# A change to a kernel

A Trainium2 kernel in raw Bass. Each change is traced through the code before it is run; then its result is given, and at the end why.

## The inputs

From the reference program:

~~~python
kernel_name = 'mk_early_fusion_embed_d1_tok_img512_r4_c27e4c'
~~~

The reference program's inputs, by name, type and shape:

~~~text
x: float32 [64, 3, 224, 224]
x_txt: int32 [64, 77]
L0_tok_W: float32 [128, 2352]
L0_tok_b: float32 [128]
L0_tok_class_token: float32 [1, 128]
L0_tok_pos_embed: float32 [65, 128]
L0_txt_p: float32 [1]
L0_attn_Wl: float32 [16, 128, 128]
L0_attn_bl: float32 [16, 128]
L0_attn_Wq: float32 [16, 128, 32]
L0_attn_Wk: float32 [16, 128, 32]
L0_attn_Wv: float32 [16, 128, 32]
L0_attn_Wo: float32 [128, 512]
L0_attn_bo: float32 [128]
L0_ffn_gate_w: float32 [16, 128]
L0_ffn_re_w1: float32 [16, 128, 512]
L0_ffn_re_b1: float32 [16, 512]
L0_ffn_re_w2: float32 [16, 512, 128]
L0_ffn_re_b2: float32 [16, 128]
L0_ffn_se_w1: float32 [2, 128, 512]
L0_ffn_se_b1: float32 [2, 512]
L0_ffn_se_w2: float32 [2, 512, 128]
L0_ffn_se_b2: float32 [2, 128]
~~~

## The kernel

This version passes the check below. Parts that the changes do not touch are left out, as marked.

~~~python
import concourse.bass as bass
from concourse import mybir
from contextlib import ExitStack
F32 = mybir.dt.float32
BF16 = mybir.dt.bfloat16
I32 = mybir.dt.int32
U32 = mybir.dt.uint32
ALU = mybir.AluOpType
ACT = mybir.ActivationFunctionType
AX = mybir.AxisListType
IMAGES, CHANNELS, SIDE = 64, 3, 224
GRID, PATCH = 8, 28
D = 128
PATCHES = GRID * GRID
TEXT = 77
SEQ = 1 + PATCHES + TEXT
TOKENS = IMAGES * SEQ
# ... lines 18 to 24 left out
EXPERTS, SHARED, HIDDEN, TOPK = 16, 2, 512, 4
ALL_EXPERTS = EXPERTS + SHARED
FB = HIDDEN // 128
TILES = TOKENS // 128
PASS = 2 * 128
PASSES = -(-TOKENS // PASS)
PADDED = PASSES * PASS
DISPATCHED = PADDED // 128
STEPS = 6
SLOT_TILES = -(-(TOKENS * TOPK // 128 + EXPERTS) // STEPS) * STEPS
LISTED = SLOT_TILES + 4
EXPERT_ROWS = TILES * 128
# ... lines 37 to 43 left out
def build(nc, x, x_txt, tok_W, tok_b, tok_cls, tok_pos, txt_p, Wl, bl, Wq, Wk, Wv, Wo, bo,
          gate_w, re_w1, re_b1, re_w2, re_b2, se_w1, se_b1, se_w2, se_b2, out):
    ctx = ExitStack()
    with ctx:
        def sb(name, shape, dt=F32):
            return ctx.enter_context(nc.sbuf_tensor(name, shape, dt))
        def sem(name):
            return ctx.enter_context(nc.semaphore(name))
        bank = [ctx.enter_context(nc.psum_tensor(f"bank{i}", [128, 512], F32)) for i in range(8)]
        hT = sb("hT", [D, PADDED])
        xT = sb("xT", [D, TOKENS + 3 * SEQ])
        EW = 2 * HIDDEN + FB
        W_ELEMS = ALL_EXPERTS * EW
        patch_wT = xT[:, 5000:5000 + PATCH_STEPS * D].rearrange("r (k d) -> r k d", k=PATCH_STEPS)
        region = sb("region", [128, W_ELEMS])
        ident = sb("ident", [128, 128])
        identb = sb("identb", [128, 128], BF16)
        centre = sb("centre", [128, 128])
        mean_of = sb("mean_of", [128, 128])
        eps_col = sb("eps_col", [128, 1])
# ... lines 64 to 74 left out
        work = sb("work", [128, 9600])
# ... lines 76 to 84 left out
        assert o + HEADS * HD <= W_ELEMS
# ... lines 86 to 96 left out
        w_raw = hT[:, 0:CHANNELS * PATCH * PATCH]
        w_over = hT[:, CHANNELS * PATCH * PATCH:CHANNELS * PATCH * PATCH + 128]
        small = hT[:, 2560:2560 + 384]
# ... lines 100 to 102 left out
        late = work[:, 9600 - 400:9600]
# ... lines 104 to 135 left out
        def setup_pool(pool):
# ... lines 137 to 140 left out
            nc.gpsimd.memset(ident[:, :], 0.0).then_inc(pool_const, 1)
            pool.wait_ge(pool_const, 1)
            nc.gpsimd.affine_select(out=ident[:, :], in_=ident[:, :], compare_op=ALU.not_equal, fill=1.0,
                                    base=0, pattern=[[-1, 128]], channel_multiplier=1).then_inc(pool_const, 1)
            nc.gpsimd.memset(mean_of[:, :], 1.0 / D).then_inc(pool_const, 1)
            nc.gpsimd.memset(eps_col[:, :], LN_EPS).then_inc(pool_const, 1)
            pool.wait_ge(pool_const, 4)
            nc.gpsimd.tensor_copy(identb[:, :], ident[:, :]).then_inc(pool_const, 1)
            nc.gpsimd.tensor_tensor(centre[:, :], ident[:, :], mean_of[:, :], ALU.subtract).then_inc(pool_const, 1)
# ... lines 150 to 156 left out
        def setup_pe(pe):
# ... lines 158 to 160 left out
            for j in range(W_BANKS):
                for k in range(min(4, PATCH_STEPS - 4 * j)):
                    step = 4 * j + k
                    for q in range(4):
                        lo = q * PATCH * PATCH + step if q < 3 else step // 7 * PATCH * PATCH + PATCH_STEPS + step % 7
                        last = nc.tensor.matmul(bank[j][q * STRIP:(q + 1) * STRIP, k * 128:(k + 1) * 128],
                                                hT[:, lo:lo + (STRIP - 1) * PATCH + 1:PATCH], ident[:, :], start=True, stop=True)
                last.then_inc(setup_mm, 1)
            pe.wait_ge(dve_const, SETUP_ROWS)
            nc.tensor.transpose(bank[7][:, 0:65], pos_raw, ident[0:65, 0:65])
            nc.tensor.transpose(bank[7][:, 65:66], clsT_src, ident[0:1, 0:1])
            nc.tensor.transpose(bank[7][:, 66:67], poly_row[:, :], ident[0:1, 0:1]).then_inc(setup_mm, 1)
        def fold_pe(pe):
            pe.wait_ge(attnw_in, 160)
            nc.tensor.transpose(bank[7][:, 68:84], bl_raw, ident[0:HEADS, 0:HEADS])
            pe.wait_ge(ffnb_in, 80)
            nc.tensor.transpose(bank[7][:, 84:100], gate_raw, ident[0:EXPERTS, 0:EXPERTS])
            nc.tensor.transpose(bank[7][:, 100:172], b1_raw, ident[0:ALL_EXPERTS * FB, 0:ALL_EXPERTS * FB]).then_inc(setup_mm, 1)
# ... lines 179 to 183 left out
            for k in range(QUADS):
                last = nc.tensor.transpose(bank[4][:, k * 128:(k + 1) * 128], wo_sb[:, k * 128:(k + 1) * 128], ident[:, :])
# ... lines 186 to 201 left out
        def setup_dve_rows(dve):
# ... lines 203 to 205 left out
            n, done = 2, 2
            while n < D:
                dve.wait_ge(dve_const, done)
                nc.vector.tensor_tensor(poly_row[:, n:n + 1], poly_row[:, n // 2:n // 2 + 1],
                                        poly_row[:, n // 2:n // 2 + 1], ALU.mult).then_inc(dve_pow, 1)
                dve.wait_ge(dve_pow, done - 1)
                nc.vector.tensor_scalar(poly_row[:, n + 1:2 * n], poly_row[:, 1:n], poly_row[:, n:n + 1], None,
                                        ALU.mult).then_inc(dve_const, 1)
                n, done = 2 * n, done + 1
            dve.wait_ge(patchw_in, 64)
            nc.vector.tensor_tensor(clsT_src, cls_raw, pos_raw[0:1, :], ALU.mult).then_inc(dve_const, 1)
            nc.vector.memset(head_rows[:, :], 0.0).then_inc(dve_const, 1)
            dve.wait_ge(dve_const, done + 2)
            for h in range(QH):
                nc.vector.memset(head_rows[32 * h:32 * h + 32, h:h + 1], 1.0).then_inc(dve_const, 1)
            nc.vector.memset(hT[:, TOKENS:], 0.0).then_inc(dve_const, 1)
            assert done + 3 + QH == SETUP_ROWS, done
# ... lines 223 to 233 left out
        def fold_dve(dve):
# ... lines 235 to 247 left out
            nc.vector.tensor_tensor(out_b[:, :], bank[6][:, 0:1], bo_col[:, :], ALU.add).then_inc(fold_ev, 1)
# ... lines 249 to 252 left out
        def carve(n, parts=128):
            a = work[0:parts, wk[0]:wk[0] + n]
# ... lines 255 to 274 left out
        tree_bc = xT[0:TEXT, 0:IMAGES * TEXT].bitcast(BF16).rearrange("p (k b t) -> p k b t", k=2, t=TEXT)
# ... lines 276 to 286 left out
        def tree_rows_dve(dve):
# ... lines 288 to 296 left out
            link(nc.vector.tensor_scalar(step, push, 2.0, -1.0, ALU.mult, ALU.add))
            link(nc.vector.memset(qlen[:, 0:1], 2.0))
            link(nc.vector.tensor_tensor_scan(qlen[:, 1:], step[:, 1:], ones_row[:, 1:], 2.0, ALU.add, ALU.max))
            link(nc.vector.tensor_tensor_scan(pushes, push, push, 0.0, ALU.add, ALU.max))
            link(nc.vector.memset(tree_rows[:, 0:1, :], 0.0))
            link(nc.vector.scalar_tensor_tensor(tree_rows[:, 0, 1:], pushes[:, 0:TEXT - 1], 2.0, qlen[:, 0:TEXT - 1],
                                                ALU.mult, ALU.subtract))
# ... lines 304 to 308 left out
            link(nc.vector.tensor_scalar(tree_rows[:, 2, :], tree_rows[:, 3, :], -1.0, 1.0, ALU.mult, ALU.add))
# ... lines 310 to 312 left out
            link(nc.vector.tensor_tensor(tree_rows[:, 1, :], push, pushes, ALU.mult))
            link(nc.vector.tensor_scalar(tree_rows[:, 1, :], tree_rows[:, 1, :], -1.0, None, ALU.add))
            link(nc.vector.tensor_copy(tree_rows_b, tree_rows[:, 0:2, :]))
            assert n[0] == TREE_ROW, n[0]
        TREE_ROW = 21
        def tree_sp(sp):
# ... lines 319 to 321 left out
            for k in range(2):
                src = tree_dram[k:k + 1, :, :].rearrange("k b t -> k (b t)").to_broadcast([TEXT, IMAGES * TEXT])
                sp.dma_start(xT[0:TEXT, 0:IMAGES * TEXT].bitcast(BF16)[:, k * IMAGES * TEXT:(k + 1) * IMAGES * TEXT],
                             src).then_inc(tree_in, 16)
        def tree_pe(pe):
# ... lines 327 to 329 left out
            for k in range(4):
                last = nc.tensor.transpose(bank[0][0:TEXT, k * IMAGES:(k + 1) * IMAGES], tree_rows[:, k, :],
                                           ident[0:IMAGES, 0:IMAGES])
# ... lines 333 to 362 left out
        hT_img = hT[:, 0:TOKENS].rearrange("p (b s) -> p b s", s=SEQ)
        def tree_dve(dve):
# ... lines 365 to 376 left out
            def turn(i, more):
                for u in range(2):
                    b0 = i * (2 * HALF) + u * HALF
                    nc.vector.tensor_tensor(par_t[u][:, :, 0:TEXT], tree_bc[:, 0, bass.ds(b0, HALF), :],
                                            tree_cols[:, 1, bass.ds(b0, HALF)].unsqueeze(2).to_broadcast([TEXT, HALF, TEXT]),
                                            ALU.is_equal).then_inc(tree_start[u], 1)
                    nc.vector.tensor_tensor(seq_t[u][:, :, 0:TEXT], tree_bc[:, 1, bass.ds(b0, HALF), :],
                                            tree_cols[:, 0, bass.ds(b0, HALF)].unsqueeze(2).to_broadcast([TEXT, HALF, TEXT]),
                                            ALU.is_equal).then_inc(tree_start[u], 1)
                    nc.vector.tensor_copy(seq_t[u][:, :, TEXT:TEXT + 2], lr_cols[:, bass.ds(b0, HALF), :]).then_inc(tree_start[u], 1)
                for lv in range(TREE_LEVELS):
                    w = 2 << lv
                    for u in range(2):
                        dve.wait_ge(tree_mm[u], i * 7 + lv + 1)
                        if lv < TREE_LEVELS - 1:
                            src = bank[2 * u][0:TEXT, 0:HALF * (TEXT + w)].rearrange("p (b c) -> p b c", b=HALF)
                            nc.vector.tensor_copy(seq_t[u][:, :, 0:TEXT], src[:, :, 0:TEXT]).then_inc(tree_ev[u], 1)
                            nc.vector.tensor_copy(seq_t[u][:, :, TEXT + w:TEXT + 2 * w],
                                                  src[:, :, TEXT:TEXT + w]).then_inc(tree_ev[u], 1)
                        else:
                            src = bank[2 * u][0:TEXT, 0:HALF * w].rearrange("p (b c) -> p b c", b=HALF)
                            nc.vector.tensor_copy(seq_t[u][:, :, TEXT + w:TEXT + 2 * w], src).then_inc(tree_ev[u], 1)
                    if lv == 1:
                        spread_x(nc.vector, dve, i, 4)
                    if lv == 3:
                        patch_out(dve, i, 0)
                        if more:
                            spread_x(nc.vector, dve, i, PIECES)
                if more:
                    spread_x(nc.vector, dve, i, PIECES + 2)
                patch_out(dve, i, 1)
                for u in range(2):
                    dve.wait_ge(tree_mm[u], i * 7 + 7)
                    nc.vector.tensor_scalar(hT_img[:, bass.ds(i * (2 * HALF) + u * HALF, HALF), 1 + PATCHES:SEQ],
                                            bank[2 * u + 1][:, 0:HALF * TEXT].rearrange("p (b t) -> p b t", b=HALF),
                                            posc[:, 1:2], None, ALU.mult).then_inc(tree_h[u], 1)
            with dve.Fori(0, TURNS_1 - 1) as i:
                turn(i, True)
            turn(TURNS_1 - 1, False)
        def tree_act(act):
            spread_x(nc.scalar, act, 0, 1)
            def turn(i, more):
                for lv in range(TREE_LEVELS - 1):
                    for u in range(2):
                        act.wait_ge(tree_mm[u], i * 7 + lv + 1)
                        nc.scalar.copy(par_t[u][:, :, 0:TEXT],
                                       bank[2 * u + 1][0:TEXT, 0:HALF * TEXT].rearrange("p (b t) -> p b t", b=HALF)).then_inc(tree_pw[u], 1)
                    if lv in (0, 2):
                        spread_x(nc.scalar, act, i, 3 + lv)
                if more:
                    spread_x(nc.scalar, act, i, PIECES + 1)
            with act.Fori(0, TURNS_1 - 1) as i:
                turn(i, True)
            turn(TURNS_1 - 1, False)
        CHUNKS = IMAGES // CHUNK_IMAGES
        assert CHUNKS // 2 == TURNS_1
# ... lines 433 to 441 left out
        xk_at = [work[:, wk[0] + r * XK:wk[0] + (r + 1) * XK] for r in range(RING)]
        x_k = [a.rearrange("r (k n) -> r k n", k=KP) for a in xk_at]
        assert wk[0] + 3 * XK <= 9600 - 400
# ... lines 445 to 448 left out
        def spread_x(engine, eng, i, p):
# ... lines 450 to 455 left out
            else:
                engine.copy(x_k[n % RING][0:CHANNELS * STRIP, :, :], xv).then_inc(xk_act, 1)
# ... lines 458 to 507 left out
        def patch_dve(dve):
# ... lines 509 to 511 left out
            nc.vector.tensor_copy(hT_img[:, :, 0:1].rearrange("p b s -> p (b s)"),
                                  posc[:, 0:1].to_broadcast([D, IMAGES])).then_inc(cls_done, 1)
        def patch_out(dve, i, u):
            dve.wait_ge(piece_mm, i * PIECES + (RING + (u + 1) * (PIECES // 2)))
            nc.vector.scalar_tensor_tensor(
                hT_img[:, bass.ds(i * (2 * CHUNK_IMAGES) + u * CHUNK_IMAGES, CHUNK_IMAGES), 1:1 + PATCHES],
                bank[4 + u][:, 0:CP].rearrange("p (b t) -> p b t", b=CHUNK_IMAGES), patch_b[:, :],
                posT[:, 1:1 + PATCHES].unsqueeze(1).to_broadcast([D, CHUNK_IMAGES, PATCHES]),
                ALU.add, ALU.mult).then_inc(patch_ev[u], 1)
        cls_done = sem("cls_done")
        slot_rows = nc.dram_tensor("slot_rows", (SLOTS, ROW), F32, kind="Internal").ap()
        FT = 2048 // 128
        assert SLOTS // 128 >= EXPERTS * TILES + LISTED - TOKENS * TOPK // 128
        fill = region[:, 0:FT * ROW].rearrange("p (j c) -> p j c", c=ROW)
        fill_ready, fill_out = sem("fill_ready"), sem("fill_out")
        SPARE = 128 * FT
        def fill_pool(pool):
            pool.wait_ge(piece_mm, RING + PIECES * TURNS_1)
            nc.gpsimd.memset(fill, 0.0).then_inc(fill_ready, 1)
            pool.wait_ge(fill_ready, 1)
            nc.gpsimd.iota(fill.bitcast(I32)[:, :, D], pattern=[[1, FT]], base=ASSIGNED,
                           channel_multiplier=FT).then_inc(fill_ready, 1)
        def fill_sp(sp):
            sp.wait_ge(fill_ready, 2)
            rows = slot_rows[0:SLOTS, :].rearrange("(f p j) c -> f p j c", p=128, j=FT)
# ... lines 537 to 624 stand in the diff
        xs = carve(2 * (MAIN + BLOCK)).rearrange("p (u s) -> p u s", u=2)
        qk = [carve(8 * SEQ).rearrange("p (k s) -> p k s", k=8) for _ in range(2)]
        v_main = [carve(HEADS * HD) for _ in range(2)]
        v_tail = carve(QUADS * HD)
        v_own = carve(HEADS * HD).rearrange("p (r j d) -> p r j d", r=SETS, j=OWN)
        nmax, rsum, rinv = (carve(HEADS) for _ in range(3))
        probs_a = [carve(OWN * MAIN) for _ in range(SETS)]
        catT = carve(SETS * SEQ).rearrange("p (r s) -> p r s", r=SETS)
        nmax_t, rsum_t, rinv_t = (carve(SETS) for _ in range(3))
        probs_t = carve(SETS * (MAIN + BLOCK)).rearrange("p (r s) -> p r s", r=SETS)
        probsT_t = carve(SETS * (MAIN + BLOCK)).rearrange("p (r s) -> p r s", r=SETS)
        q_tail = carve(HEADS * BLOCK).rearrange("p (g h s) -> p g h s", g=QUADS, h=QH)
        assert wk[0] <= 9600, wk[0]
        QZ_AT = W_ELEMS - HEADS * SEQ - HEADS * MAIN
        probs_b = [region[:, QZ_AT + r * OWN * MAIN:QZ_AT + (r + 1) * OWN * MAIN] for r in range(SETS)]
        probs = (probs_a, probs_b)
# ... lines 641 to 683 left out
        def st_fill(pe, u):
            for p in range(2):
                rows = slice(2 * HD * p, 2 * HD * p + 2 * HD)
# ... lines 687 to 692 left out
        def s_fill(pe, u):
            for g in range(QUADS):
                for r in range(SETS):
                    rows = slice(HD * r, HD * r + HD)
# ... lines 697 to 701 left out
        def tt_fill(pe):
            for r in range(SETS):
                last = nc.tensor.transpose(bank[5][:, r * 128:(r + 1) * 128], probs_t[:, r, 0:MAIN], ident[:, :])
# ... lines 705 to 709 left out
        def attn_pe(pe):
# ... lines 711 to 732 left out
            def image(i, u, first):
                w = 1 - u
                def t_fill(r):
# ... lines 736 to 738 left out
                    for j in range(OWN):
                        last = nc.tensor.transpose(bank[r][:, j * MAIN:(j + 1) * MAIN],
                                                   probs[u][r][:, j * MAIN:(j + 1) * MAIN], ident[:, :])
# ... lines 742 to 805 left out
        def attn_pool(pool):
            def stage(u, at_col):
                nc.gpsimd.tensor_copy(xs[:, u, 0:SEQ], xT[:, at_col]).then_inc(xs_ready, 1)
            def spread(u):
                nc.gpsimd.tensor_tensor(q_tail[:, :, :, 0:TAIL],
                                        qk[u][:, 0:QUADS, MAIN:SEQ].unsqueeze(2).to_broadcast([128, QUADS, QH, TAIL]),
                                        head_rows[:, :].unsqueeze(1).unsqueeze(3).to_broadcast([128, QUADS, QH, TAIL]), ALU.mult).then_inc(qt_ready, 1)
            def own_values():
                nc.gpsimd.tensor_tensor(v_own, v_tail.rearrange("p (r d) -> p r d", r=SETS).unsqueeze(2).to_broadcast([128, SETS, OWN, HD]),
                                        head_rows[:, :].unsqueeze(1).unsqueeze(3).to_broadcast([128, SETS, OWN, HD]),
                                        ALU.mult).then_inc(vo_ready, 1)
            def norm_tail():
                for r in range(SETS):
                    nc.gpsimd.tensor_scalar(probs_t[:, r, 0:SEQ], probs_t[:, r, 0:SEQ], rinv_t[:, r:r + 1], 0.0,
                                            ALU.mult, ALU.add).then_inc(normt_done, 1)
            def norm(v, r):
                for j in range(OWN):
                    n = OWN * r + j
# ... lines 824 to 830 stand in the diff
            nc.gpsimd.memset(q_tail[:, :, :, TAIL:], 0.0).then_inc(pad_ready, 1)
            nc.gpsimd.memset(probsT_t[:, :, 0:MAIN], 0.0).then_inc(pad_ready, 1)
            nc.gpsimd.memset(probs_t[:, :, SEQ:], 0.0).then_inc(pad_ready, 1)
            pool.wait_ge(dve_const, SETUP_ROWS)
            pool.wait_ge(pad_ready, PADS)
            def image(i, u, head):
                w = 1 - u
                if not head:
                    pool.wait_ge(st_mm, at(i, u, 2, 2))
                    settle(pool)
                pool.wait_ge(qk_ev, at(i, u, 3, 3 + 2))
                settle(pool)
                spread(w)
                for r in range(SETS - 1):
                    pool.wait_ge(rinv_done, at(i, u, SETS, SETS + r + 1))
                    settle(pool)
# ... lines 847 to 863 left out
        def attn_act(act):
            def v_evac(u):
                nc.scalar.copy(v_main[u], bank[7][:, :]).then_inc(v_ev, 1)
            def v_tail_evac():
                nc.scalar.copy(v_tail, bank[6][:, 0:SETS * HD]).then_inc(v_ev, 1)
            def tail_exps(p):
                for k in range(2):
                    r = 2 * p + k
                    nc.scalar.activation(probs_t[:, r, 0:SEQ], probs_t[:, r, 0:SEQ], ACT.Exp, bias=nmax_t[:, r:r + 1],
                                         scale=-1.0, accum_out=rsum_t[:, r:r + 1]).then_inc(expt_done, 1)
            def image(i, u, head):
                w = 1 - u
                def exps(r):
                    for j in range(OWN):
# ... lines 878 to 880 left out
                        nc.scalar.activation(p, p, ACT.Exp, bias=nmax[:, n:n + 1], scale=-1.0,
# ... lines 882 to 892 left out
                else:
                    act.wait_ge(t_mm, at(i, u, SETS, SETS))
                    nc.scalar.copy(probsT[:, SETS - 1, :, 0:MAIN],
# ... lines 896 to 899 left out
                if not head:
                    act.wait_ge(f_mm, at(i, u, SETS, SETS))
                    for p in range(2):
                        nc.scalar.copy(catT[:, 2 * p:2 * p + 2, :],
# ... lines 904 to 908 left out
        def attn_dve(dve):
            dve.sem_inc(resid, 1)
            def qk_evac(u, j):
                n = min(3, 8 - 3 * j)
                nc.vector.tensor_tensor(qk[u][:, 3 * j:3 * j + n, :],
                                        bank[6 + j % 2][:, 0:n * SEQ].rearrange("p (k s) -> p k s", k=n),
                                        qkv_b[:, 3 * j:3 * j + n].unsqueeze(2).to_broadcast([128, n, SEQ]),
                                        ALU.add).then_inc(qk_ev, 1)
            def tail_maxes(p):
                settle(dve)
                for k in range(2):
                    r = 2 * p + k
                    nc.vector.tensor_tensor_reduce(probs_t[:, r, 0:SEQ], bank[6 + p][:, k * SEQ:(k + 1) * SEQ], mask_tail[:, k, :],
                                                   -1.0, 3.0e38, ALU.add, ALU.min, accum_out=nmax_t[:, r:r + 1]).then_inc(maxt_done, 1)
            def tail_inverse():
                nc.vector.reciprocal(rinv_t, rsum_t).then_inc(rinvt_done, 1)
# ... lines 925 to 927 left out
            def image(i, u, head, first):
                w = 1 - u
                def mask_maxes(r):
                    dve.wait_ge(s_mm[r], at(i, u, 1, 2))
                    settle(dve)
                    for j in range(OWN):
                        n = OWN * r + j
                        nc.vector.tensor_tensor_reduce(probs[w][r][:, j * MAIN:(j + 1) * MAIN], bank[r][:, j * MAIN:(j + 1) * MAIN],
                                                       mask_main[:, 0, :], -1.0, 3.0e38, ALU.add, ALU.min,
                                                       accum_out=nmax[:, n:n + 1]).then_inc(max_done, 1)
                def inverse(r):
                    dve.wait_ge(exp_done, at(i, u, HEADS, HEADS + OWN * r + OWN))
                    nc.vector.reciprocal(rinv[:, OWN * r:OWN * r + OWN], rsum[:, OWN * r:OWN * r + OWN]).then_inc(rinv_done, 1)
# ... lines 941 to 952 left out
                if not head:
                    if not first:
                        dve.wait_ge(o_mm, at(i, u, 1, 0))
                        here = hT[:, bass.ds(i * (2 * SEQ) + (u - 1) * SEQ, SEQ)]
                        nc.vector.scalar_tensor_tensor(here, bank[4][:, 0:SEQ], out_b[:, :], here, ALU.add, ALU.add).then_inc(resid, 1)
# ... lines 958 to 986 left out
            here = hT[:, (IMAGES - 1) * SEQ:IMAGES * SEQ]
            nc.vector.scalar_tensor_tensor(here, bank[4][:, 0:SEQ], out_b[:, :], here, ALU.add, ALU.add).then_inc(resid, 1)
# ... lines 989 to 1008 left out
        GT = 4
# ... lines 1010 to 1019 left out
        before = carve(64).bitcast(BF16)
        ones_b = carve(64).bitcast(BF16)
        assert wk[0] <= 9600, wk[0]
# ... lines 1023 to 1028 left out
        rstd = [carve(GT) for _ in range(2)]
# ... lines 1030 to 1046 left out
        assert wk[0] <= 9600 - KEEP, (wk[0], 9600 - KEEP)
        SEND_W = GT * TOPK * ROW
        SEND_AT = TOKENS + 3 * SEQ - SENDS * SEND_W
        send = [xT[:, SEND_AT + q * SEND_W:SEND_AT + (q + 1) * SEND_W].rearrange("p (t k c) -> p t k c", t=GT, k=TOPK)
# ... lines 1051 to 1061 left out
        def tiles_in(g):
            return min(GT, TILES - g * GT)
        def sent_before(g):
            return sum(16 * TOPK * tiles_in(h) for h in range(g % SENDS, g, SENDS))
# ... lines 1066 to 1087 left out
        def front_pe(pe):
            def turn(g):
                if g == 0:
                    pe.wait_ge(maxt_done, SETS * (IMAGES + 1))
                    pe.wait_ge(resid, IMAGES + 1)
                else:
                    pe.wait_ge(normed, GT * g)
                for j in range(GT):
                    t = g * GT + j
                    last = nc.tensor.transpose(bank[6][:, j * 128:(j + 1) * 128], hT[:, t * 128:(t + 1) * 128], ident[:, :])
                last.then_inc(fr_turned, 1)
            def turn_back(g):
# ... lines 1100 to 1102 left out
                for j in range(GT):
                    last = nc.tensor.transpose(bank[7][:, j * 128:(j + 1) * 128], send[g % SENDS][:, j, 0, 0:D], ident[:, :])
# ... lines 1105 to 1144 left out
            turn(0)
# ... lines 1146 to 1148 left out
            for g in range(GROUPS):
                more = g + 1 < GROUPS
                if more:
                    turn(g + 1)
# ... lines 1153 to 1163 left out
        def front_act(act):
            def normalise(g):
                q = g % SENDS
                if g == 0:
                    act.wait_ge(tables_ready, 1)
                if g >= SENDS:
                    act.wait_ge(sent[q], sent_before(g))
                act.wait_ge(scaled, g + 1)
                for j in range(GT):
                    nc.scalar.activation(send[q][:, j, :, 0:D], bank[6][:, j * 128:(j + 1) * 128].unsqueeze(1).to_broadcast([128, TOPK, D]),
                                         ACT.Identity, scale=rstd[g % 2][:, j:j + 1], bias=shift[g % 2][:, j:j + 1]).then_inc(normed, 1)
# ... lines 1175 to 1179 left out
            def gelus(g, v):
                for e in range(SHARED):
                    for k in range(FB):
# ... lines 1183 to 1186 left out
                        nc.scalar.activation(act_s[e][:, k, :], bank[k][:, 0:PASS], ACT.Gelu,
                                             bias=b1T[:, (EXPERTS + e) * FB + k:(EXPERTS + e) * FB + k + 1]).then_inc(sh_act, 1)
            normalise(0)
            exps(0)
            for g in range(GROUPS):
                gelus(g, 0)
                if g + 1 < GROUPS:
                    normalise(g + 1)
# ... lines 1195 to 1197 left out
        def front_dve(dve):
# ... lines 1199 to 1203 left out
            def scales(g):
                dve.wait_ge(fr_turned, g + 1)
                for j in range(GT):
                    n[0] += 1
                    nc.vector.bn_stats(stats6[:, j, :], bank[6][:, j * 128:(j + 1) * 128]).then_inc(front_v, 1)
                dve.wait_ge(front_v, n[0])
                for j in range(GT):
                    n[0] += 1
                    nc.vector.bn_aggr(meanvar[:, j, :], stats6[:, j, :]).then_inc(front_v, 1)
                dve.wait_ge(front_v, n[0])
                y = rstd[g % 2]
                link(nc.vector.tensor_scalar(var_e, meanvar[:, :, 1], LN_EPS, None, ALU.add))
                link(nc.vector.tensor_scalar(half_y.bitcast(I32), var_e.bitcast(I32), 1, None, ALU.arith_shift_right))
                link(nc.vector.tensor_scalar(y.bitcast(I32), half_y.bitcast(I32), -1, RSQRT_SEED, ALU.mult, ALU.add))
                for _ in range(4):
                    link(nc.vector.scalar_tensor_tensor(half_y, y, -0.5, y, ALU.mult, ALU.mult))
                    link(nc.vector.tensor_tensor(half_y, half_y, var_e, ALU.mult))
                    link(nc.vector.scalar_tensor_tensor(y, half_y, 1.5, y, ALU.add, ALU.mult))
                nc.vector.scalar_tensor_tensor(shift[g % 2], meanvar[:, :, 0], -1.0, y, ALU.mult, ALU.mult).then_inc(scaled, 1)
# ... lines 1223 to 1235 left out
            def gate_in(g):
# ... lines 1237 to 1239 left out
                nc.vector.tensor_tensor(logits, got, row1.unsqueeze(2).to_broadcast(bc), ALU.subtract).then_inc(gate_x, 1)
            def gate_top(g):
                dve.wait_ge(gate_e, 2 * g + 1)
                link(nc.vector.tensor_reduce(row1, logits, AX.X, ALU.add))
                link(nc.vector.reciprocal(row2, row1))
                link(nc.vector.tensor_tensor(logits, logits, row2.unsqueeze(2).to_broadcast(bc), ALU.mult))
# ... lines 1246 to 1249 left out
                nc.vector.tensor_tensor(top_e, top_v[:, :, 0:TOPK], top_v[:, :, 0:1].to_broadcast([128, GT, TOPK]),
# ... lines 1251 to 1256 left out
                link(nc.vector.tensor_tensor(hit, top_f.unsqueeze(3).to_broadcast(bck),
                                             e_iota.unsqueeze(1).unsqueeze(1).to_broadcast(bck), ALU.is_equal))
            def gate_weights(g):
                w = send[g % SENDS][:, :, :, D + 1]
                dve.wait_ge(gate_e, 2 * g + 2)
                link(nc.vector.tensor_reduce(row1, top_e, AX.X, ALU.add))
                link(nc.vector.reciprocal(row2, row1))
                link(nc.vector.tensor_tensor(w, top_e, row2.unsqueeze(2).to_broadcast([128, GT, TOPK]), ALU.mult))
                link(nc.vector.tensor_tensor(picked, hit, w.unsqueeze(3).to_broadcast(bck), ALU.mult))
                link(nc.vector.tensor_reduce(combine[:, g * GT:(g + 1) * GT, :], picked.rearrange("p t k e -> p t e k"), AX.X, ALU.add))
                nc.vector.tensor_scalar(chosen.rearrange("p (t e) -> p t e", e=EXPERTS), combine[:, g * GT:(g + 1) * GT, :], 0.0, None,
                                        ALU.is_gt).then_inc(chosen_ready, 1)
            def slots_of(g):
                m = tiles_in(g)
                dve.wait_ge(rank_mm, g + 1)
                link(nc.vector.tensor_tensor(slots[:, 0:m, :], bank[5][:, GE:GE + m * EXPERTS].rearrange("p (t e) -> p t e", e=EXPERTS),
                                             next_slot.unsqueeze(1).to_broadcast([128, m, EXPERTS]), ALU.add))
                link(nc.vector.tensor_tensor(next_slot, next_slot, bank[5][:, 2 * GE:2 * GE + EXPERTS], ALU.add))
                link(nc.vector.tensor_tensor(picked[:, 0:m, :, :], hit[:, 0:m, :, :],
                                             slots[:, 0:m, :].unsqueeze(2).to_broadcast([128, m, TOPK, EXPERTS]), ALU.mult))
                link(nc.vector.tensor_reduce(slot_f[:, 0:m, :], picked[:, 0:m, :, :], AX.X, ALU.add))
                nc.vector.tensor_copy(send_to[g % SENDS][:, 0:m, :], slot_f[:, 0:m, :]).then_inc(slots_ready, 1)
            def add_shared(g, v):
                p = g * 2 + v
                dve.wait_ge(sh_out, (p + 1) * SHARED)
                here = hT[:, p * PASS:(p + 1) * PASS]
                nc.vector.scalar_tensor_tensor(here, bank[4][:, 0:PASS], 1.0 / SHARED, here, ALU.mult, ALU.add).then_inc(sh_add, 1)
            def lists():
                link(nc.vector.tensor_tensor(n_rows, next_slot, first_slot, ALU.subtract))
                link(nc.vector.tensor_scalar(n_up, n_rows, 127.0, None, ALU.add))
                link(nc.vector.tensor_scalar(n_shift, n_up, 7, None, ALU.arith_shift_right))
                link(nc.vector.tensor_copy(tiles_f, n_shift))
                link(nc.vector.tensor_tensor_scan(last_tile, tiles_f, tiles_f, 0.0, ALU.add, ALU.max))
                link(nc.vector.tensor_scalar(jump, tiles_f, -128.0, float(EXPERT_ROWS), ALU.mult, ALU.add))
                link(nc.vector.memset(listed_f, float(SHARED)))
                link(nc.vector.tensor_scalar(first_f, tile_iota, 128.0, None, ALU.mult))
                for e in range(EXPERTS):
                    link(nc.vector.tensor_scalar(beyond, tile_iota, last_tile[:, e:e + 1], None, ALU.is_ge))
                    if e < EXPERTS - 1:
                        link(nc.vector.tensor_tensor(listed_f, listed_f, beyond, ALU.add))
                    link(nc.vector.scalar_tensor_tensor(first_f, beyond, jump[:, e:e + 1], first_f, ALU.mult, ALU.add))
# ... lines 1298 to 1300 left out
            scales(0)
# ... lines 1302 to 1306 left out
            for g in range(GROUPS):
                more = g + 1 < GROUPS
                if more:
                    scales(g + 1)
# ... lines 1311 to 1333 left out
        def carve_x(n, parts=128):
            a = xT[0:parts, xk[0]:xk[0] + n]
# ... lines 1336 to 1344 left out
        assert xk[0] <= TOKENS
# ... lines 1346 to 1351 left out
        def routed_sp(sp):
# ... lines 1353 to 1358 left out
            for r in range(STEPS):
                load(r, slice(r, r + 1))
# ... lines 1361 to 1365 left out
            for r in range(2):
                sp.wait_ge(turn_ev, (TURNS - 1) * STEPS + r + 1)
                sp.wait_ge(to_ready, (TURNS - 1) * STEPS + r + 1)
                load(r, slice(SLOT_TILES + r, SLOT_TILES + r + 1))
        def routed_pe(pe):
            def turn(c, got):
                pe.wait_ge(slot_in[c % STEPS], got)
                nc.tensor.transpose(bank[c % 2][:, 0:128], slot_x[c % STEPS][:, 0:D], ident[:, :]).then_inc(turned, 1)
# ... lines 1374 to 1378 left out
            turn(0, 16)
            turn(1, 16)
# ... lines 1381 to 1383 left out
            with pe.Fori(0, TURNS) as i:
                for u in range(STEPS):
                    pe.wait_ge(turn_ev, i * STEPS + u + 1)
                    turn(u + 2, (i + (u + 2) // STEPS) * 16 + 16)
# ... lines 1388 to 1397 left out
        def routed_act(act):
            with act.Fori(0, TURNS) as i:
                for u in range(STEPS):
                    act.wait_ge(r_mm, i * STEPS + u + 1)
                    act.wait_ge(r_out, i * STEPS + u + 1)
                    for k in range(FB):
                        nc.scalar.activation(act_r[u % 2][:, k, :], bank[2 + u % 2][:, k * 128:(k + 1) * 128], ACT.Gelu,
                                             bias=tile_w[u % 3][:, 2 * HIDDEN + k:2 * HIDDEN + k + 1]).then_inc(r_act, 1)
        def routed_dve(dve):
# ... lines 1407 to 1415 left out
            def output_of(r, copied):
                dve.wait_ge(to_ready, copied)
                nc.vector.tensor_scalar(y_row[r], bank[4 + r % 2][:, 0:D], y_end[r][:, 1:2], None, ALU.mult).then_inc(r_ev, 1)
            def turn_out(c):
                nc.vector.tensor_copy(slot_xT[c % 2], bank[c % 2][:, 0:128]).then_inc(turn_ev, 1)
            for c in range(2):
                weights_of(c, slice(c, c + 1))
# ... lines 1423 to 1451 left out
        CGROUPS = -(-TILES // CT)
# ... lines 1453 to 1461 left out
        def group(j):
            return range(j * CT, min((j + 1) * CT, TILES))
        def final_pe(pe):
            def weights_turned(j):
                if j >= 2:
                    pe.wait_ge(comb_ev, j - 1)
                for t in group(j):
                    last = nc.tensor.transpose(bank[2 + j % 2][0:EXPERTS, (t - j * CT) * 128:(t - j * CT + 1) * 128],
                                               combine[:, t, :], ident[:, :])
# ... lines 1471 to 1474 left out
            for j in range(CGROUPS):
# ... lines 1476 to 1480 left out
                for t in group(j):
                    at_t = slice((t - j * CT) * 128, (t - j * CT + 1) * 128)
                    nc.tensor.matmul(bank[j % 2][:, at_t], hT[:, t * 128:(t + 1) * 128], ident[:, :], start=True, stop=False)
                    last = nc.tensor.matmul(bank[j % 2][:, at_t], combT[j % 2][:, at_t], b2_rows[:, :], start=False, stop=True)
                last.then_inc(y_mm, 1)
        def final_act(act):
            act.wait_ge(comb_const, 4)
            for j in range(CGROUPS):
# ... lines 1489 to 1491 left out
                m = len(group(j)) * 128
                nc.scalar.copy(combT[j % 2][0:EXPERTS, 0:m], bank[2 + j % 2][0:EXPERTS, 0:m]).then_inc(comb_ev, 1)
        y_step, z_pair = sem("y_step"), sem("z_pair")
        def final_dve(dve):
# ... lines 1496 to 1503 left out
            for j in range(CGROUPS):
                n = len(group(j))
# ... lines 1506 to 1508 left out
                nc.vector.tensor_tensor(z[:, 0:n, 0, :], z[:, 0:n, 0, :], z[:, 0:n, 1, :], ALU.add).then_inc(y_step, 1)
# ... lines 1510 to 1513 left out
                nc.vector.tensor_tensor(o, z[:, 0:n, 0, :], bank[j % 2][:, 0:n * 128].rearrange("p (t d) -> p t d", t=n),
                                        ALU.add).then_inc(y_step, 1)
                dve.wait_ge(y_step, 2 * j + 2)
                dve.wait_ge(z_pair, j + 1)
                nc.vector.tensor_tensor(o, o, z[:, 0:n, 2, :], ALU.add).then_inc(y_add, 1)
        def final_pool(pool):
            for j in range(CGROUPS):
                n = len(group(j))
                z = z_in[j % ZR]
                pool.wait_ge(z_got[j % ZR], 16 * (j // ZR + 1))
                nc.gpsimd.tensor_tensor(z[:, 0:n, 2, :], z[:, 0:n, 2, :], z[:, 0:n, 3, :], ALU.add).then_inc(z_pair, 1)
        def final_sp(sp):
            def load(j):
                n = len(group(j))
# ... lines 1528 to 1534 left out
            for j in range(CGROUPS):
                n = len(group(j))
# ... lines 1537 to 1542 left out
                sp.wait_ge(y_out[r], 16 * (-(-(CGROUPS - r) // OR)))
        block = ctx.enter_context(nc.Block())
        @block.sync
        def _(sp):
            setup_loads(sp)
            patch_first_sp(sp, 0)
            tree_sp(sp)
            patch_first_sp(sp, 1)
            patch_sp(sp)
            fold_loads(sp)
            weights_sp(sp)
            routed_sp(sp)
            final_sp(sp)
        @block.gpsimd
        def _(pool):
            setup_pool(pool)
# ... lines 1559 to 1565 stand in the diff
            routed_pool(pool)
            final_pool(pool)
# ... lines 1568 to 1574 stand in the diff
            final_act(act)
        @block.vector
        def _(dve):
            setup_dve_rows(dve)
            tree_rows_dve(dve)
            setup_dve(dve)
# ... lines 1581 to 1587 stand in the diff
            final_dve(dve)
        @block.tensor
        def _(pe):
            setup_pe(pe)
            tree_pe(pe)
            for u in range(2):
                pe.wait_ge(tree_h[u], IMAGES // (2 * HALF) + 1)
                pe.wait_ge(patch_ev[u], CHUNKS // 2 + 1)
# ... lines 1596 to 1602 stand in the diff
            final_pe(pe)
_INS = ['x', 'x_txt', 'L0_tok_W', 'L0_tok_b', 'L0_tok_class_token', 'L0_tok_pos_embed', 'L0_txt_p', 'L0_attn_Wl',
        'L0_attn_bl', 'L0_attn_Wq', 'L0_attn_Wk', 'L0_attn_Wv', 'L0_attn_Wo', 'L0_attn_bo', 'L0_ffn_gate_w',
        'L0_ffn_re_w1', 'L0_ffn_re_b1', 'L0_ffn_re_w2', 'L0_ffn_re_b2', 'L0_ffn_se_w1', 'L0_ffn_se_b1',
        'L0_ffn_se_w2', 'L0_ffn_se_b2']
def kernel(**inputs):
    import numpy as _np
    import concourse.bacc as _bacc
    from concourse import mybir as _mybir
    from concourse.bass_utils import run_bass_kernel_spmd as _run
    nc = _bacc.Bacc("TRN2", target_bir_lowering=False, num_devices=1)
    arrays, args = {}, []
    for name in _INS:
        a = _np.ascontiguousarray(inputs[name])
        arrays[f"in_{name}_dram"] = a
        args.append(nc.dram_tensor(f"in_{name}_dram", a.shape, _mybir.dt.from_np(a.dtype), kind="ExternalInput").ap())
# ... lines 1619 to 1622 left out
~~~

## The check

Each version is built for the chip and then run in the instruction-level simulator with its race detector on. The run must end, and the outputs must be finite and agree with the reference within bounds. A version can fail by a data race, a semaphore race, a deadlock, NaN or inf, wrong values, a read of memory that it has not written, or a refusal by the build. The simulator fills memory that was never written with NaN and refuses most reads of bytes that still belong to an earlier tile.

## Change 1, to the kernel above

~~~diff
--- before.py
+++ after.py
@@ -537,88 +537,92 @@
             for f in range(FILLS):
                 sp.dma_start(rows[f, :, :, :], fill).then_inc(fill_out, 16)
             sp.wait_ge(fill_out, 16 * FILLS)
-        LW = 256
-        UNITS = -(-TOKENS // LW)
-        LGROUPS = 4
-        PER = UNITS // LGROUPS
-        norm_sems = [sem(f"ln_{n}") for n in ("centred", "copied", "squared", "var", "sd", "rs", "spread", "done")]
-        class Norm:
-            def __init__(self, index):
-                self.units, self.groups = index * UNITS, index * LGROUPS
-                self.over = self.units + UNITS
-                self.centred, self.copied, self.squared, self.var, self.sd, self.rs, self.spread, self.done = norm_sems
-                self.sq = [work[:, u * LW:(u + 1) * LW] for u in range(3)]
-                self.sdev = work[:, 3 * LW:3 * LW + TILES]
-                self.rstd = work[:, 3 * LW + TILES:3 * LW + 2 * TILES]
-            def cols(self, k):
-                return slice(k * LW, min(k * LW + LW, TOKENS))
-            def tiles(self, k):
-                return range(2 * k, min(2 * k + 2, TILES))
-            def group(self, c):
-                return range(c * PER, (c + 1) * PER)
-            def group_tiles(self, c):
-                return slice(2 * c * PER, min(2 * (c + 1) * PER, TILES))
-            def pe_variance(self, pe, c):
-                def variance(k):
-                    pe.wait_ge(self.squared, self.units + k + 1)
-                    if c and k == c * PER:
-                        pe.wait_ge(self.sd, self.groups + c)
-                    for t in self.tiles(k):
-                        last = nc.tensor.matmul(bank[2][:, t:t + 1], self.sq[k % 3][:, (t - 2 * k) * 128:(t - 2 * k + 1) * 128],
-                                                mean_of[:, 0:1], start=True, stop=True)
-                    last.then_inc(self.var, 1)
-                for k in self.group(c):
-                    if k >= 2:
-                        pe.wait_ge(self.copied, self.units + k - 1)
-                    n = len(self.tiles(k)) * 128
-                    nc.tensor.matmul(bank[k % 2][:, 0:n], centre[:, :], hT[:, self.cols(k)],
-                                     start=True, stop=True).then_inc(self.centred, 1)
-                    if k > c * PER + 1:
-                        variance(k - 2)
-                for k in self.group(c)[-2:]:
-                    variance(k)
-            def pe_spread(self, pe, c):
-                pe.wait_ge(self.rs, self.groups + c + 1)
-                for k in self.group(c):
-                    if k >= 2:
-                        pe.wait_ge(self.done, self.units + k - 1)
-                    for t in self.tiles(k):
-                        last = nc.tensor.transpose(bank[(3, 7)[k % 2]][:, (t - 2 * k) * 128:(t - 2 * k + 1) * 128],
-                                                   self.rstd[:, t:t + 1].to_broadcast([128, 128]), ident[:, :])
-                    last.then_inc(self.spread, 1)
-            def pe(self, pe):
-                for c in range(LGROUPS + 1):
-                    if c < LGROUPS:
-                        self.pe_variance(pe, c)
-                    if c:
-                        self.pe_spread(pe, c - 1)
-            def act(self, act):
-                for c in range(LGROUPS):
-                    for k in self.group(c):
-                        act.wait_ge(self.centred, self.units + k + 1)
-                        n = len(self.tiles(k)) * 128
-                        nc.scalar.copy(xT[:, self.cols(k)], bank[k % 2][:, 0:n]).then_inc(self.copied, 1)
-                    act.wait_ge(self.var, self.units + (c + 1) * PER)
-                    here = self.group_tiles(c)
-                    nc.scalar.activation(self.sdev[:, here], bank[2][:, here], ACT.Sqrt, bias=eps_col[:, :]).then_inc(self.sd, 1)
-            def pool(self, pool):
-                for k in range(UNITS):
-                    pool.wait_ge(self.copied, self.units + k + 1)
-                    if k >= 3:
-                        pool.wait_ge(self.var, self.units + k - 2)
-                    x = xT[:, self.cols(k)]
-                    nc.gpsimd.tensor_tensor(self.sq[k % 3][:, 0:len(self.tiles(k)) * 128], x, x, ALU.mult).then_inc(self.squared, 1)
-            def dve(self, dve):
-                for c in range(LGROUPS):
-                    dve.wait_ge(self.sd, self.groups + c + 1)
-                    here = self.group_tiles(c)
-                    nc.vector.reciprocal(self.rstd[:, here], self.sdev[:, here]).then_inc(self.rs, 1)
-                    for k in self.group(c):
-                        dve.wait_ge(self.spread, self.units + k + 1)
-                        x = xT[:, self.cols(k)]
-                        nc.vector.tensor_tensor(x, x, bank[(3, 7)[k % 2]][:, 0:len(self.tiles(k)) * 128], ALU.mult).then_inc(self.done, 1)
-        norm1 = Norm(0)
-        assert LGROUPS * PER == UNITS
+        NT = 4
+        TURN_AHEAD = 3
+        def in_bank(g, j):
+            return bank[2 * (g % TURN_AHEAD) + j // 2][:, j % 2 * 128:(j % 2 + 1) * 128]
+        NGROUPS = -(-TILES // NT)
+        x_tok = [work[:, b * NT * 128:(b + 1) * NT * 128] for b in range(2)]
+        at_n = 2 * NT * 128
+        stats_n = work[:, at_n:at_n + 2 * NT * 6].rearrange("p (b t c) -> p b t c", b=2, c=6)
+        meanvar_n = work[:, at_n + 48:at_n + 48 + 2 * NT * 2].rearrange("p (b t c) -> p b t c", b=2, c=2)
+        sd_n, rstd_n, shift_n = (work[:, at_n + 64 + k * 2 * NT:at_n + 64 + (k + 1) * 2 * NT].rearrange("p (b t) -> p b t", b=2)
+                                 for k in range(3))
+        n1_turned, n1_stats, n1_var, n1_sd, n1_rs, n1_scaled, n1_normed, n1_back, n1_done = (sem(n) for n in (
+            "n1_turned", "n1_stats", "n1_var", "n1_sd", "n1_rs", "n1_scaled", "n1_normed", "n1_back", "n1_done"))
+        n1_dnormed = sem("n1_dnormed")
+        def by_act(g):
+            return sum(len(n1_tiles(h)[:2]) for h in range(g + 1))
+        def by_dve(g):
+            return sum(len(n1_tiles(h)[2:]) for h in range(g + 1))
+        def n1_tiles(g):
+            return range(min(NT, TILES - g * NT))
+        def norm1_pe(pe):
+            def turn(g):
+                if g >= TURN_AHEAD:
+                    pe.wait_ge(n1_normed, by_act(g - TURN_AHEAD))
+                    pe.wait_ge(n1_dnormed, by_dve(g - TURN_AHEAD))
+                for j in n1_tiles(g):
+                    t = g * NT + j
+                    last = nc.tensor.transpose(in_bank(g, j), hT[:, t * 128:(t + 1) * 128], ident[:, :])
+                last.then_inc(n1_turned, 1)
+            def back(g):
+                pe.wait_ge(n1_normed, by_act(g))
+                pe.wait_ge(n1_dnormed, by_dve(g))
+                if g >= 2:
+                    pe.wait_ge(n1_done, g - 1)
+                for j in n1_tiles(g):
+                    last = nc.tensor.transpose(bank[6 + g % 2][:, j * 128:(j + 1) * 128], x_tok[g % 2][:, j * 128:(j + 1) * 128], ident[:, :])
+                last.then_inc(n1_back, 1)
+            for g in range(TURN_AHEAD):
+                turn(g)
+            for g in range(NGROUPS):
+                back(g)
+                if g + TURN_AHEAD < NGROUPS:
+                    turn(g + TURN_AHEAD)
+        def norm1_dve(dve):
+            def stats(g):
+                n = len(n1_tiles(g))
+                dve.wait_ge(n1_turned, g + 1)
+                for j in n1_tiles(g):
+                    nc.vector.bn_stats(stats_n[:, g % 2, j, :], in_bank(g, j)).then_inc(n1_stats, 1)
+                dve.wait_ge(n1_stats, g * NT + n)
+                for j in n1_tiles(g):
+                    nc.vector.bn_aggr(meanvar_n[:, g % 2, j, :], stats_n[:, g % 2, j, :]).then_inc(n1_var, 1)
+            def normalise(g):
+                for j in n1_tiles(g)[2:]:
+                    nc.vector.tensor_scalar(x_tok[g % 2][:, j * 128:(j + 1) * 128], in_bank(g, j),
+                                            rstd_n[:, g % 2, j:j + 1], shift_n[:, g % 2, j:j + 1], ALU.mult, ALU.add).then_inc(n1_dnormed, 1)
+            def scales(g):
+                n = len(n1_tiles(g))
+                dve.wait_ge(n1_sd, g + 1)
+                nc.vector.reciprocal(rstd_n[:, g % 2, 0:n], sd_n[:, g % 2, 0:n]).then_inc(n1_rs, 1)
+                dve.wait_ge(n1_rs, g + 1)
+                nc.vector.scalar_tensor_tensor(shift_n[:, g % 2, 0:n], meanvar_n[:, g % 2, 0:n, 0], -1.0, rstd_n[:, g % 2, 0:n],
+                                               ALU.mult, ALU.mult).then_inc(n1_scaled, 1)
+                dve.wait_ge(n1_scaled, g + 1)
+            stats(0)
+            for g in range(NGROUPS):
+                scales(g)
+                if g + 1 < NGROUPS:
+                    stats(g + 1)
+                normalise(g)
+        def norm1_act(act):
+            def put(g):
+                n = len(n1_tiles(g))
+                act.wait_ge(n1_back, g + 1)
+                nc.scalar.copy(xT[:, g * NT * 128:(g * NT + n) * 128], bank[6 + g % 2][:, 0:n * 128]).then_inc(n1_done, 1)
+            for g in range(NGROUPS):
+                n = len(n1_tiles(g))
+                act.wait_ge(n1_var, g * NT + n)
+                nc.scalar.activation(sd_n[:, g % 2, 0:n], meanvar_n[:, g % 2, 0:n, 1], ACT.Sqrt, bias=eps_col[:, :]).then_inc(n1_sd, 1)
+                if g:
+                    put(g - 1)
+                act.wait_ge(n1_scaled, g + 1)
+                for j in n1_tiles(g)[:2]:
+                    nc.scalar.activation(x_tok[g % 2][:, j * 128:(j + 1) * 128], in_bank(g, j), ACT.Identity,
+                                         scale=rstd_n[:, g % 2, j:j + 1], bias=shift_n[:, g % 2, j:j + 1]).then_inc(n1_normed, 1)
+            put(NGROUPS - 1)
         wk[0] = 0
         BLOCK = 32
         SETS, OWN = 4, 4
@@ -824,7 +828,7 @@
                     p = probs[v][r][:, j * MAIN:(j + 1) * MAIN]
                     nc.gpsimd.tensor_scalar(p, p, rinv[:, n:n + 1], 0.0, ALU.mult, ALU.add).then_inc(norm_done, 1)
             nc.gpsimd.memset(xT[:, TOKENS:], 0.0).then_inc(pad_ready, 1)
-            pool.wait_ge(norm1.done, norm1.over)
+            pool.wait_ge(n1_done, NGROUPS)
             stage(0, slice(0, SEQ))
             stage(1, slice(SEQ, 2 * SEQ))
             nc.gpsimd.memset(xs[:, :, SEQ:], 0.0).then_inc(pad_ready, 1)
@@ -1559,7 +1563,6 @@
             attn_masks_pool(pool)
             patch_pool(pool)
             fill_pool(pool)
-            norm1.pool(pool)
             attn_pool(pool)
             tables_pool(pool)
             dispatch_pool(pool)
@@ -1568,7 +1571,7 @@
         @block.scalar
         def _(act):
             tree_act(act)
-            norm1.act(act)
+            norm1_act(act)
             attn_act(act)
             front_act(act)
             routed_act(act)
@@ -1581,7 +1584,7 @@
             tree_dve(dve)
             fold_dve(dve)
             dve.wait_ge(cls_done, 1)
-            norm1.dve(dve)
+            norm1_dve(dve)
             attn_dve(dve)
             front_dve(dve)
             routed_dve(dve)
@@ -1596,7 +1599,7 @@
             pe.wait_ge(cls_done, 1)
             fold_pe(pe)
             pe.wait_ge(fold_ev, FOLD_EV)
-            norm1.pe(pe)
+            norm1_pe(pe)
             attn_pe(pe)
             front_pe(pe)
             routed_pe(pe)
~~~

### Trace

1. The hunks in order.
- Hunk 1 drops class `Norm` (units of 256 columns, banks 0, 1, 2, 3, 7, eight semaphores). It adds a token-major layer norm: groups of `NT = 4` tiles, banks 0 to 5 for turned input, banks 6 and 7 for turning back, `work[:, 0:1112]`, and ten semaphores `n1_*`.
- Hunk 2 makes the pool wait on `n1_done >= NGROUPS` instead of `norm1.done`.
- Hunk 3 removes `norm1.pool` from the pool stream.
- Hunks 4 to 6 call `norm1_act`, `norm1_dve`, `norm1_pe` in the old places.

2. Sizes. SEQ = 1+64+77 = 142, TOKENS = 64*142 = 9088, TILES = 71, NGROUPS = 18. Groups 0 to 16 have 4 tiles and group 17 has 3. `by_act` adds 2 per group, so `by_act(17)` = 36. `by_dve` adds 2 for groups 0 to 16 and 1 for the last, so `by_dve(17)` = 35. ACT increments once per j in `[:2]` and DVE once per j in `[2:]`, which matches.

3. Work layout. x_tok occupies 0 to 512 and 512 to 1024. `at_n` = 1024. `stats_n` has 48 columns, 1024 to 1072, as b=2, t=4, c=6. `meanvar_n` is 1072 to 1088, 2*4*2 = 16. The three 8-column arrays run 1088 to 1112. Nothing overlaps and every rearrange divides evenly.

4. Are banks 0 to 7 free when `turn(0)` starts? PE first waits `tree_h[u]`, `patch_ev[u]`, `cls_done` and `fold_ev >= FOLD_EV`. Tree results leave banks 1 and 3 through DVE ops that increment `tree_h`, and patch results leave banks 4 and 5 through `patch_ev`. Bank 6 is read by `out_b`, which increments `fold_ev`. The evacuations of banks 4 and 7 are in left-out lines of `fold_dve`; FOLD_EV is meant to cover them but its value is not printed. The old work columns, `work[:, 0:1112]`, were tree buffers; PE reads of them precede `n1_turned` in PE order, and DVE and ACT write there only after it.

5. First trips. PE turns 0, 1, 2 into banks 0-1, 2-3, 4-5 and then sits in `back(0)` on normed 2 and dnormed 2. DVE runs `stats(0)` (`n1_stats` 4, `n1_var` 4) and waits `n1_sd` 1. ACT waits `n1_var` 4, does Sqrt, and waits `n1_scaled` 1. DVE does reciprocal, waits `n1_rs` 1, forms shift, waits `n1_scaled` 1. ACT normalises tiles 0 and 1 while DVE runs `stats(1)` on banks 2-3 and then `normalise(0)` on bank 1. `back(0)` goes ahead into bank 6; `turn(3)` waits 2 and 2, already met. ACT meets `n1_var` 8, does sd(1), and `put(0)` waits `n1_back` 1. `back(1)` needs ACT's normalise(1), after `n1_scaled` 2, which needs only sd(1). No cycle appears.

6. A middle trip, g = 9 (slot 1, banks 0-1). `turn(9)` waits by_act(6) = 14 and by_dve(6) = 14, so both readers of banks 0-1 are finished. `stats(9)` for these banks finished before `n1_var` 40, which precedes anything that frees them. `back(9)` into bank 7 waits `n1_done` 8, meaning puts 0 to 7, and put(7) was the last reader of bank 7. DVE's `stats(9)` comes before `normalise(8)`; it needs turn(9), issued after back(6), so DVE never waits on its own later work.

7. Does a slot of x_tok get overwritten while PE still turns it back? ACT writes x_tok[1] for g = 9 after `put(8)`, which waited `n1_back` 9, so back(7) is complete. DVE's write has no direct wait on `n1_back`. Its chain is `n1_sd` 10: sd(9) comes after put(7) on ACT, which waited `n1_back` 8, covering backs 0 to 7. The chain reaches exactly far enough.

8. The small slots at g = 9. `rstd_n` and `shift_n` slot 1 were last read by normalise(7) on both engines; back(7) waited for both counts, and sd(9) comes after `n1_back` 8, so DVE's rewrite is ordered. `sd_n` slot 1 was last read by reciprocal(7); ACT waited `n1_scaled` 9 before issuing sd(9). `meanvar_n` slot 1 is rewritten by `stats(9)`, issued after `scales(8)`; its readers sd(7) and shift(7) precede `n1_sd` 9 and `n1_scaled` 8. `stats_n` slot 1 was read by bn_aggr(7), behind the same waits.

9. Same-engine reads after writes on VectorE: the Trainium skill's VectorE page warns that the DRAIN does not make these safe. bn_stats to bn_aggr has `n1_stats >= g * NT + n`; reciprocal to shift has `n1_rs`; shift to normalise has the trailing `n1_scaled` wait. The read of `meanvar_n` in shift goes through ACT's `n1_sd`. All are waited.

10. Could ACT and DVE meet in one PSUM bank? The PSUM page makes any two engines in one bank and quadrant an error, reads included. ACT reads j = 0, 1 in bank 2*(g%3); DVE normalises j = 2, 3 in bank 2*(g%3)+1. The concurrent `stats(g+1)` lies in the next pair, and PE writes the third pair or banks 6/7. ACT's put reads the bank opposite to the one PE is filling. The split by `j // 2` keeps them apart.

11. Last trip, g = 17: 3 tiles. `n1_stats` and `n1_var` waits are 68+3 = 71, the total. ACT does two tiles, DVE one, and `back(17)` waits 36 and 35. `put(17)` copies 384 columns to xT 8704 to 9088. `n1_done` ends at 18.

12. Operands: fp32 transposes of SBUF tiles into PSUM against fp32 `ident`; bn_stats from PSUM, Sqrt with a bias column, Identity with column scale and bias all occur in `front_dve`/`front_act` or the old code. One PSUM tensor input at most per VectorE op. Values: (x - mean)*rstd per token, var + eps under the root, the same quantity as the removed matmuls formed. No GpSimd operand touches PSUM.

13. Hunks 2 and 3. Pool's `xs` overlaps x_tok[0], but its first write follows `n1_done` 18, which follows back(17), hence every read of x_tok and both normalise streams. The chain then reaches PE if attn_pe starts on `xs_ready`; those lines are left out. The memset of `xT[:, TOKENS:]` now runs sooner, right after `fill_pool`. tree_bc ends at column 4928 and patch_wT starts at 5000; step indices suggest 21 steps, ending at 7688. `fill_pool` also waited for all pieces' matmuls. No printed line uses the tail earlier.

14. Removed waits: every old `norm1` wait went with its increments, and the one outside user was changed. Ten semaphores replace eight, each with a single incrementing engine.

15. Weighing: no fault follows from printed lines. The riskiest access is DVE's write of x_tok with no direct wait on `n1_back`; `dve.wait_ge(n1_sd, g + 1)` closes it through `put(g - 1)` on ACT. What remains is unprinted: FOLD_EV's cover of bank 4 and early users of the xT tail. The forecast is a pass.

Verdict before the run: it passes the check (chance of passing: 89 in 100).

### Result

The version passed the check. It also gave the right result on a Trainium2 chip.

## Why change 1 passed

A near version failed with a data race:

~~~text
PsumBankConflict: PSUM bank conflict (core 0): DVE READ(bank0) and the earlier Activation READ(bank0) both use PSUM bank 0, partitions 0-31, and nothing orders them: the earlier instruction is Activation instruction #107 and engine DVE is only synchronized with Activation instructions through #105.
Prior Instruction I-2168 : ACT Activation out=[dt.float32@work_set+128:[[9600, 128], [1, 128]]] in=[dt.float32@bank0_set+128:[[512, 128], [1, 128]], dt.float32@work_set+1105:[[9600, 128], [1, 1]], dt.float32@work_set+1097:[[9600, 128], [1, 1]], 0] func=ActivationFunctionType.Identity  update:S[n1_normed]++1
[cut]
~~~

From that version to this one (the hunks that bear on the fault; 2 others are left out):

~~~diff
--- before.py
+++ after.py
@@ -540,5 +540,6 @@
         NT = 4
         TURN_AHEAD = 3
-        n1_bank = [bank[k] for k in (0, 1, 4)]
+        def in_bank(g, j):
+            return bank[2 * (g % TURN_AHEAD) + j // 2][:, j % 2 * 128:(j % 2 + 1) * 128]
         NGROUPS = -(-TILES // NT)
         x_tok = [work[:, b * NT * 128:(b + 1) * NT * 128] for b in range(2)]
@@ -572,5 +573,5 @@
                     pe.wait_ge(n1_done, g - 1)
                 for j in n1_tiles(g):
-                    last = nc.tensor.transpose(bank[2 + g % 2][:, j * 128:(j + 1) * 128], x_tok[g % 2][:, j * 128:(j + 1) * 128], ident[:, :])
+                    last = nc.tensor.transpose(bank[6 + g % 2][:, j * 128:(j + 1) * 128], x_tok[g % 2][:, j * 128:(j + 1) * 128], ident[:, :])
                 last.then_inc(n1_back, 1)
             for g in range(TURN_AHEAD):
@@ -591,5 +592,5 @@
             def normalise(g):
                 for j in n1_tiles(g)[2:]:
-                    nc.vector.tensor_scalar(x_tok[g % 2][:, j * 128:(j + 1) * 128], n1_bank[g % TURN_AHEAD][:, j * 128:(j + 1) * 128],
+                    nc.vector.tensor_scalar(x_tok[g % 2][:, j * 128:(j + 1) * 128], in_bank(g, j),
                                             rstd_n[:, g % 2, j:j + 1], shift_n[:, g % 2, j:j + 1], ALU.mult, ALU.add).then_inc(n1_dnormed, 1)
             def scales(g):
@@ -611,5 +612,5 @@
                 n = len(n1_tiles(g))
                 act.wait_ge(n1_back, g + 1)
-                nc.scalar.copy(xT[:, g * NT * 128:(g * NT + n) * 128], bank[2 + g % 2][:, 0:n * 128]).then_inc(n1_done, 1)
+                nc.scalar.copy(xT[:, g * NT * 128:(g * NT + n) * 128], bank[6 + g % 2][:, 0:n * 128]).then_inc(n1_done, 1)
             for g in range(NGROUPS):
                 n = len(n1_tiles(g))
@@ -620,5 +621,5 @@
                 act.wait_ge(n1_scaled, g + 1)
                 for j in n1_tiles(g)[:2]:
-                    nc.scalar.activation(x_tok[g % 2][:, j * 128:(j + 1) * 128], n1_bank[g % TURN_AHEAD][:, j * 128:(j + 1) * 128], ACT.Identity,
+                    nc.scalar.activation(x_tok[g % 2][:, j * 128:(j + 1) * 128], in_bank(g, j), ACT.Identity,
                                          scale=rstd_n[:, g % 2, j:j + 1], bias=shift_n[:, g % 2, j:j + 1]).then_inc(n1_normed, 1)
             put(NGROUPS - 1)
~~~

The place where the near version broke is the four-tile split of one group: `norm1_act` normalises `n1_tiles(g)[:2]` while `norm1_dve` normalises `n1_tiles(g)[2:]`, both after `n1_scaled`, with no wait between them. The PSUM page makes two engines in one bank and quadrant a collision, reads against reads and disjoint columns included.

`return bank[2 * (g % TURN_AHEAD) + j // 2][:, j % 2 * 128:(j % 2 + 1) * 128]` keeps them apart: j = 0, 1 sit in the even bank of a pair, j = 2, 3 in the odd one.

The near version had one bank per group, `n1_bank = [bank[k] for k in (0, 1, 4)]`. Its message names an ACT Identity read of bank0 at column 128, writing work+128 with operands at 1097 and 1105: tile j = 1 in slot 0. DVE was synchronized through Activation #105, and the read is #107; likely #105 is group 0's Sqrt and the DVE read is `normalise(0)`, though its instruction is cut.

The pairs now fill banks 0 to 5, so the turn back moved to `bank[6 + g % 2]`, outside them. Reuse of a pair is held by the waits on `by_act(g - TURN_AHEAD)` and `by_dve(g - TURN_AHEAD)`. The run on the chip also gave the right result.

The trace in hindsight. The forecast was right. Step 10 decided it, naming the ACT and DVE reads and closing them with `j // 2`.

Step 5 is false in "which needs only sd(1)": `n1_scaled` 2 also needs `n1_rs` 2 and follows `stats(1)` and `normalise(0)` in DVE's order. No cycle arises from these, so its end stands.

The counts in steps 2, 3, 6, 7, 8 and 11 recount correctly. Step 15 ranked the `x_tok` reuse as riskiest, though the near version broke at step 10's split. Its closing `put(g - 1)` is one trip off when read with the same g as `n1_sd`: ACT issues the Sqrt of group g before put(g - 1), so the wait reaches put(g - 2), as step 7 has it for g = 9. That still covers the slot.

Steps 4 and 13 rested on left-out lines: what FOLD_EV covers and who uses the xT tail. The simulator pass shows no race there in that run; the right result on the chip does not prove those orders.

To carry over. When tiles of one group are split between ScalarE and VectorE without a wait between the two streams, check that each engine's tiles lie in PSUM banks of their own, even if both only read, and that the other buffers still have banks outside them.
